# A change to a kernel

A Trainium2 kernel in raw Bass. Each change is traced through the code before it is run; then its result is given, and at the end why.

## The inputs

From the reference program:

~~~python
kernel_name = 'mk_decoder_postln_d2_seqx_r8_5334b3'
~~~

The reference program's inputs, by name, type and shape:

~~~text
x: float32 [16, 128, 256]
ctx_2048: float32 [16, 128, 256]
L0_attn_W: float32 [512, 256]
L0_attn_b: float32 [512]
L0_xattn_ssm_kernel: float32 [16, 256]
L0_xattn_D: float32 [16]
L0_ffn_select_weight: float32 [8, 256, 8]
L0_ffn_select_mean_diff: float32 [8, 256]
L0_ffn_imp_center: float32 [8]
L0_ffn_imp_slope: float32 [8]
L0_ffn_lora_update: float32 [8, 256, 8]
L0_ffn_lora_degen: float32 [8, 256, 8]
L0_ffn_bias_w: float32 [8, 256]
L0_ffn_debias_w: float32 [8, 256]
L1_attn_Wq: float32 [256, 256]
L1_attn_Wk: float32 [64, 256]
L1_attn_Wv: float32 [64, 256]
L1_attn_Wo: float32 [256, 256]
L1_xattn_ln_w: float32 [256]
L1_xattn_ln_b: float32 [256]
L1_xattn_wq: float32 [2048, 256]
L1_xattn_wq_scale: float32 []
L1_xattn_q_in_scale: float32 [256]
L1_xattn_wqx: float32 [2048, 256]
L1_xattn_wqx_scale: float32 []
L1_xattn_qx_in_scale: float32 [256]
L1_xattn_wk: float32 [1024, 256]
L1_xattn_wk_scale: float32 []
L1_xattn_k_in_scale: float32 [256]
L1_xattn_wv: float32 [1024, 256]
L1_xattn_wv_scale: float32 []
L1_xattn_v_in_scale: float32 [256]
L1_xattn_w_kv_x: float32 [2048, 256]
L1_xattn_qln_w: float32 [128]
L1_xattn_qln_b: float32 [128]
L1_xattn_kln_w: float32 [128]
L1_xattn_kln_b: float32 [128]
L1_xattn_qxln_w: float32 [128]
L1_xattn_qxln_b: float32 [128]
L1_xattn_kxln_w: float32 [128]
L1_xattn_kxln_b: float32 [128]
L1_xattn_wproj: float32 [256, 4096]
L1_xattn_proj_w_scale: float32 []
L1_xattn_proj_in_scale: float32 []
L1_xattn_proj_smooth: float32 [4096]
L1_ffn_w_gate: float32 [256, 8]
L1_ffn_w1: float32 [8, 256, 512]
L1_ffn_w3: float32 [8, 256, 512]
L1_ffn_w2: float32 [8, 512, 256]
~~~

## The kernel

This version passes the check below. Parts that the changes do not touch are left out, as marked.

~~~python
import numpy as np
import concourse.bass as bass
from concourse import mybir
from contextlib import ExitStack
F32, F32R, BF16 = mybir.dt.float32, mybir.dt.float32r, mybir.dt.bfloat16
I32, U16 = mybir.dt.int32, mybir.dt.uint16
ACT = mybir.ActivationFunctionType
ALU = mybir.AluOpType
AX = mybir.AxisListType
B, S, C = 16, 128, 256
P = 128
CB = C // P
# ... lines 13 to 20 left out
FW = SEL + UPD + NE0
HQ, HKV, HD = 16, 4, 16
# ... lines 23 to 29 left out
E, I = 8, 512
IB = I // P
SOFTCAP = 30.0
# ... lines 33 to 44 left out
class Links:
    def __init__(self, eng, sem):
        self.eng, self.sem, self.base, self.n, self.i, self.per = eng, sem, 0, 0, None, 0
    def enter(self, i, per):
        self.base, self.n, self.i, self.per = self.base + self.n, 0, i, per
    def leave(self, trips):
        assert self.n == self.per, (self.n, self.per)
        self.base, self.n, self.i = self.base + self.per * trips, 0, None
    def __call__(self, ins):
# ... lines 54 to 56 left out
        self.eng.wait_ge(self.sem, at if self.i is None else self.i * self.per + at)
# ... lines 58 to 85 left out
def build(nc, io, stop=99):
    ctx = ExitStack()
    with ctx:
        held = []
        def sem(name):
            held.append(nc.alloc_semaphore(name=name))
            return held[-1]
        def layer(f, *a, **k):
            f(*a, **k, **args)
            nc.clear_and_free_semaphores(list(held))
            held.clear()
            nc.all_engine_barrier()
        def sbuf(c, name, shape, dt):
            return c.enter_context(nc.sbuf_tensor(name, shape, dt))
        X = sbuf(ctx, "X", [P, B, C], F32)
        XT = sbuf(ctx, "XT", [P, CB, TOK], F32)
# ... lines 102 to 104 left out
        ps = [ctx.enter_context(nc.psum_tensor(f"ps{i}", [P, W512], F32)) for i in range(8)]
        def col(name, k=0):
            a = SMALL[name][0] + k
            return small[:, a:a + 1]
        def cols(name):
# ... lines 110 to 114 left out
        args = dict(nc=nc, io=io, sem=sem, sbuf=sbuf, X=X, XT=XT, small=small, ident=ident, ps=ps,
                    col=col, cols=cols)
        with ExitStack() as conv_ctx:
            ct = sbuf(conv_ctx, "ct", [P, CB, TOK], F32)
            d_ct = nc.alloc_semaphore(name="context_loaded")
            layer(scan_layer, ct, d_ct)
            layer(norm_layer, "n0", from_channels=True)
            layer(conv_layer, ct, d_ct)
        layer(norm_layer, "n1", from_channels=True)
        if stop > 2:
            layer(routed_layer)
        with ExitStack() as quant_ctx:
            quant = Quant(quant_ctx, sbuf) if stop > 3 else None
# ... lines 128 to 134 stand in the diff
                layer(norm_layer, "n3", back=False, stats=row_stats)
            if stop > 4:
                layer(quant_layer, row_stats, quant)
        if stop > 4:
            experts = Experts(ctx, sbuf, nc) if stop > 5 else None
            layer(norm_layer, "n4", experts=experts, stats=row_stats)
        if stop > 5:
            layer(moe_layer, experts)
            layer(norm_layer, "n5", back=False, through=(io["sums"], io["out"]))
            return
        out_done = sem("out_done")
        with nc.Block() as block:
            @block.sync
            def _(sp):
                sp.dma_start(io["out"].rearrange("b t c -> t b c"), X[:, :, :]).then_inc(out_done, 16)
                sp.wait_ge(out_done, 16)
def norm_layer(tag, nc, io, sem, sbuf, X, XT, small, ident, ps, col, cols, from_channels=False,
               back=True, dst=None, eps=LN_EPS, experts=None, affine=None, through=None, stats=None, early=None):
    gate = experts and experts.gate
    dst = X if dst is None else dst
    ctx = ExitStack()
    HB = B // 2
    with ctx:
        st = stats if stats is not None else sbuf(ctx, tag + "_st", [P, B, 6], F32)
# ... lines 159 to 167 left out
        s_cst = sem(tag + "_cst")
# ... lines 169 to 173 left out
        def tile(b):
            if from_channels:
                return ps[b // 2][:, (b % 2) * C:(b % 2 + 1) * C]
            return X[:, b, :]
        with nc.Block() as block:
            if through:
                @block.sync
                def _(sp):
                    halves = [slice(half * HB, half * HB + HB) for half in range(2)]
                    for half, h in enumerate(halves):
                        sp.dma_start(X[:, h, :], through[0][half * HB * P:(half + 1) * HB * P, :].rearrange(
                            "(b p) c -> p b c", p=P)).then_inc(d_in[half], 16)
                    for half, h in enumerate(halves):
                        sp.wait_ge(s_norm, half * BY_DVE + BY_DVE)
                        sp.wait_ge(s_norma, half * 2 + 2)
                        sp.dma_start(through[1][h, :, :].rearrange("b t c -> t b c"), X[:, h, :]).then_inc(d_out, 16)
                    sp.wait_ge(d_out, 32)
# ... lines 191 to 197 stand in the diff
                    sp.dma_start(gate[:, :, :], io["w_gate"].rearrange("(k p) n -> p k n", p=P)).then_inc(d_gate, 16)
                    experts.load_up(sp, io, range(0, E // 2))
            @block.tensor
            def _(pe):
                if from_channels:
                    for b in range(B):
                        for k in range(CB):
                            mm = pe.transpose(tile(b)[:, k * P:(k + 1) * P], XT[:, k, b * S:(b + 1) * S], ident[:, :])
# ... lines 206 to 218 left out
                if gate is not None:
                    pe.wait_ge(d_gate, 16)
                if back:
                    for tg in range(NTG):
# ... lines 223 to 228 left out
                                b = tg * 4 + j
                                mm = pe.transpose(ps[tg * 2 + k][:, j * P:(j + 1) * P],
                                                  dst[:, b, k * P:(k + 1) * P], ident[:, :])
                            mm.then_inc(s_back, 1)
                        if gate is not None and tg:
                            logits(tg - 1)
                    if gate is not None:
                        logits(NTG - 1).then_inc(s_gate, 1)
# ... lines 237 to 242 stand in the diff
                        out, bank = XT[:, k, tg * W512:(tg + 1) * W512], ps[tg * 2 + k][:, :]
                        if affine:
                            ins = act.activation(out, bank, ACT.Identity, bias=col(affine[1], k), scale=col(affine[0], k))
                        else:
                            ins = act.activation(out, bank, ACT.Copy)
                        ins.then_inc(s_free, 1)
                for half in range(2):
                    act.wait_ge(s_shift, half + 1)
                    for b in range(half * HB + BY_DVE, half * HB + HB):
                        act.activation(dst[:, b, :], tile(b), ACT.Identity, bias=shift[:, b:b + 1],
                                       scale=rstd[:, b:b + 1]).then_inc(s_norma, 1)
# ... lines 254 to 257 left out
                if back:
                    act.wait_ge(s_free, NTG * CB)
            @block.gpsimd
            def _(pool):
                pool.memset(power[:, :], -0.5).then_inc(s_cst, 1)
                pool.wait_ge(s_cst, 1)
                for half in range(2):
# ... lines 265 to 270 stand in the diff
                def statistics(half):
                    if through:
                        dve.wait_ge(d_in[half], 16)
                    if stats is None:
                        for b in range(half * HB, half * HB + HB):
                            if from_channels and b % 2 == 0:
                                dve.wait_ge(s_tok, b // 2 + 1)
# ... lines 278 to 301 left out
def scan_layer(ct, d_ct, nc, io, sem, sbuf, X, XT, small, ident, ps, col, cols):
    ctx = ExitStack()
    with ctx:
# ... lines 305 to 310 left out
        s_id, s_mm, s_act, s_zero, s_scan, s_add = (sem("a_" + n) for n in
                                                    ("id", "mm", "act", "zero", "scan", "add"))
        with nc.Block() as block:
# ... lines 314 to 323 left out
            def _(pe):
                pe.wait_ge(d_w, 32)
                for tg in range(NTG):
# ... lines 327 to 329 left out
                    for m in range(4):
# ... lines 331 to 333 left out
                        mm.then_inc(s_mm, 1)
            @block.scalar
            def _(act):
                for tg in range(NTG):
                    if tg >= 2:
                        act.wait_ge(s_scan, 2 * (tg - 1))
                    for m in range(4):
                        act.wait_ge(s_mm, 4 * tg + m + 1)
                        out = (gate if m < CB else val)[:, tg % 2, m % CB, :]
                        act.activation(out, ps[(tg % 2) * 4 + m][:, :], ACT.Sigmoid if m < CB else ACT.Tanh,
                                       bias=col("ab", m)).then_inc(s_act, 1)
            @block.gpsimd
            def _(pool):
                pool.memset(ident[:, :], 0.0).then_inc(s_id, 1)
                pool.wait_ge(s_id, 1)
                pool.affine_select(out=ident[:, :], in_=ident[:, :], compare_op=ALU.not_equal, fill=1.0,
                                   base=0, pattern=[[-1, P]], channel_multiplier=1).then_inc(s_id, 1)
# ... lines 351 to 369 left out
def conv_layer(ct, d_c, nc, io, sem, sbuf, X, XT, small, ident, ps, col, cols):
    ctx = ExitStack()
    with ctx:
# ... lines 373 to 378 left out
        s_rev, s_tz, s_kv, s_mm, s_prod, s_red, s_add = (sem("b_" + n) for n in
# ... lines 380 to 386 left out
        def head(u):
            return u.b * 4 + u.g // 2
        with nc.Block() as block:
            @block.sync
            def _(sp):
                def load(u):
                    if u.g % 2 == 0:
                        if u.before(8):
                            sp.wait_ge(s_mm, u.n - 6)
                        sp.dma_start(tz[:, u.g // 2, :], io["toep"][bass.ds(head(u), 1), :, :].rearrange(
                            "a p n -> (a p) n")).then_inc(d_t[u.g // 2], 16)
# ... lines 398 to 402 left out
            def _(pool):
                pool.memset(rev[:, :], 0.0).then_inc(s_rev, 1)
                pool.wait_ge(s_rev, 1)
                pool.affine_select(out=rev[:, :], in_=rev[:, :], compare_op=ALU.not_equal, fill=1.0,
                                   base=-(P - 1), pattern=[[1, P]], channel_multiplier=1).then_inc(s_rev, 1)
                pool.wait_ge(d_c, 16)
                def products(u):
                    if u.before(2):
                        pool.wait_ge(s_mm, u.n - 1)
# ... lines 412 to 420 left out
            def _(pe):
                def conv(u):
                    pe.wait_ge(s_kv, u.n + 1)
                    if u.g % 2 == 0:
                        pe.wait_ge(s_tz, head(u) + 1)
# ... lines 426 to 430 left out
                    pe.matmul(hi[:, :], t[:, 0:P], kv[:, u.g % 2, 1, :], start=False, stop=True).then_inc(s_mm, 1)
                skewed(pe, CH // 4, 8, [(conv, 0)])
            @block.vector
            def _(dve):
# ... lines 435 to 441 left out
                def queries(u):
                    dve.wait_ge(s_mm, u.n + 1)
                    half = (u.g % 2) * HB
                    for k in range(CB):
                        if u.before(1):
                            dve.wait_ge(s_red, 2 * u.n - 1 + k)
                        q = xt_v[:, k, half:half + HB, bass.ds(head(u) * CD, CD)]
                        dve.tensor_tensor(prod[:, k, :].rearrange("p (b j i) -> p b j i", j=CD, i=CD),
                                          ps[(u.g % 2) * 2 + k][:, :].rearrange("p (b j i) -> p b j i", j=CD, i=CD),
                                          q.unsqueeze(2).to_broadcast([P, HB, CD, CD]), ALU.mult).then_inc(s_prod, 1)
                    for k in range(CB):
                        dve.wait_ge(s_prod, 2 * u.n + 1 + k)
                        o = res_v[:, k, half:half + HB, bass.ds(head(u) * CD, CD)]
                        dve.tensor_reduce(o, prod[:, k, :].rearrange("p (b j i) -> p b j i", j=CD, i=CD),
                                          AX.X, ALU.add).then_inc(s_red, 1)
# ... lines 457 to 460 left out
def routed_layer(nc, io, sem, sbuf, X, XT, small, ident, ps, col, cols):
    ctx = ExitStack()
    with ctx:
# ... lines 464 to 467 left out
        cst = sbuf(ctx, "cst", [P, FW], F32)
# ... lines 469 to 477 left out
        mx = sbuf(ctx, "mx", [P, B], F32)
# ... lines 479 to 485 left out
        s_one, s_pr, s_cm, s_cst, s_mm, s_u, s_z, s_ex, s_mk, s_t, s_te, s_o, s_x, s_link = (
            sem("c_" + n) for n in ("one", "pr", "cm", "cst", "mm", "u", "z", "ex", "mk", "t", "te", "o", "x", "link"))
        def over(a, n):
            return a.unsqueeze(2).to_broadcast([P, B, n])
        with nc.Block() as block:
# ... lines 491 to 512 left out
            def _(pe):
# ... lines 514 to 519 left out
                pe.wait_ge(s_cst, 1)
                for b in range(B):
# ... lines 522 to 524 left out
                    if b % 2:
                        mm.then_inc(s_mm, 1)
# ... lines 527 to 531 left out
                for b in range(B):
                    pe.wait_ge(s_te, b // 4 + 1)
                    if b >= 8 and b % 2 == 0:
                        pe.wait_ge(s_x, b - 6)
                    mm = pe.matmul(ps[4 + (b // 2) % 4][:, (b % 2) * C:(b % 2 + 1) * C], mkt[:, b, :], lw[:, :],
                                   start=True, stop=True)
                    if b % 2:
                        mm.then_inc(s_o, 1)
            @block.scalar
            def _(act):
# ... lines 542 to 545 left out
                act.activation(gt[:, :, :], sc[:, :, :], ACT.Exp, scale=-1.0).then_inc(s_ex, 1)
                for q in range(B // 4):
                    act.wait_ge(s_t, q + 1)
                    act.activation(mkt[:, 4 * q:4 * q + 4, :],
                                   ps[q][0:UPD + NE0, :].rearrange("p (b s) -> p b s", b=4), ACT.Copy).then_inc(s_te, 1)
            @block.vector
            def _(dve):
# ... lines 553 to 563 left out
                dve.tensor_copy(cst[:, :], ps[0][:, 0:FW]).then_inc(s_cst, 1)
                dve.wait_ge(s_cst, 1)
                dve.wait_ge(s_one, 1)
                for q in range(B // 2):
                    dve.wait_ge(s_mm, q + 1)
# ... lines 569 to 577 left out
                mm_ = cst[:, SEL + UPD:FW].unsqueeze(1).to_broadcast([P, B, NE0])
                link(dve.scalar_tensor_tensor(xm[:, :, :], xm[:, :, :], -2.0, mm_, ALU.mult, ALU.add))
                link(dve.tensor_tensor(xm[:, :, :], xm[:, :, :], over(xx[:, :], NE0), ALU.add))
                link(dve.reciprocal(xm[:, :, :], xm[:, :, :]))
                link(dve.tensor_tensor(sc[:, :, :], sc[:, :, :], xm[:, :, :], ALU.mult))
                link(dve.tensor_tensor(sc[:, :, :], sc[:, :, :],
                                       cols("center").unsqueeze(1).to_broadcast([P, B, NE0]), ALU.subtract))
                link(dve.tensor_tensor(sc[:, :, :], sc[:, :, :],
                                       cols("slope").unsqueeze(1).to_broadcast([P, B, NE0]), ALU.mult))
                dve.tensor_scalar(sc[:, :, :], sc[:, :, :], -87.0, None, ALU.max).then_inc(s_z, 1)
                dve.wait_ge(s_ex, 1)
                link(dve.tensor_scalar(gt[:, :, :], gt[:, :, :], 1.0, None, ALU.add))
                link(dve.reciprocal(gt[:, :, :], gt[:, :, :]))
                link(dve.tensor_reduce(mx[:, :], gt[:, :, :], AX.X, ALU.max))
                link(dve.tensor_tensor(eq[:, :, :], gt[:, :, :], over(mx[:, :], NE0), ALU.is_ge))
                link(dve.tensor_tensor(eq[:, :, :], eq[:, :, :],
                                       prio[:, :].unsqueeze(1).to_broadcast([P, B, NE0]), ALU.mult))
                link(dve.tensor_reduce(pm[:, :], eq[:, :, :], AX.X, ALU.max))
                link(dve.tensor_tensor(eq[:, :, :], eq[:, :, :], over(pm[:, :], NE0), ALU.is_equal))
                link(dve.tensor_scalar(keep[:, :], mx[:, :], -1.0, 2.0, ALU.mult, ALU.add))
                link(dve.tensor_tensor(mk[:, :, UPD:UPD + NE0], eq[:, :, :], over(mx[:, :], NE0), ALU.mult))
# ... lines 599 to 604 left out
                for b in range(B):
                    dve.wait_ge(s_o, b // 2 + 1)
                    dve.scalar_tensor_tensor(X[:, b, :], X[:, b, :], keep[:, b:b + 1],
                                             ps[4 + (b // 2) % 4][:, (b % 2) * C:(b % 2 + 1) * C],
                                             ALU.mult, ALU.add).then_inc(s_x, 1)
                dve.wait_ge(s_x, B)
class CausalWeights:
    def __init__(self, ctx, sbuf, nc):
        self.wq = sbuf(ctx, "d_wq", [P, CB, C], F32)
        self.wk = sbuf(ctx, "d_wk", [P, CB, P], F32)
        self.wv = sbuf(ctx, "d_wv", [P, CB, HKV * HD], F32)
# ... lines 616 to 622 stand in the diff
            sp.dma_start(dst[:, :, :], io[name].rearrange("(k p) n -> p k n", p=P)).then_inc(self.loaded, 16)
# ... lines 624 to 629 stand in the diff
def causal_layer(held_weights, row_stats, quant, nc, io, sem, sbuf, X, XT, small, ident, ps, col, cols):
    ctx = ExitStack()
    with ctx:
# ... lines 633 to 645 stand in the diff
        rec = sbuf(ctx, "rec", [P, 2, HKV, QB], F32)
# ... lines 647 to 654 stand in the diff
        def rows(h):
            return slice(h * ROWS, (h + 1) * ROWS)
        def head(u, h):
            return HKV * u.b + h + 1
        def batches(stages):
            for step in range(B + max(lag for _, lag in stages)):
                for stage, lag in stages:
                    if 0 <= step - lag < B:
                        stage(Batch(step - lag))
        with nc.Block() as block:
            @block.sync
            def _(sp):
                weights.load(sp, 0)
# ... lines 668 to 681 stand in the diff
                        pool.tensor_tensor(pr[:, u.par, h, :, :], pr[:, u.par, h, :, :],
                                           rec[:, u.par, h, :].unsqueeze(2).to_broadcast([P, QB, P]), ALU.mult
                                           ).then_inc(s_pn, 1)
                    return stage
                def low(u):
                    i = u.b - 4
                    if 0 <= i < PIECES:
                        weights.low(pool, 0, i)
                    elif PIECES <= i < PIECES + 2:
                        weights.rows_low(pool, 0, i - PIECES)
                batches([(low, 1)] + [(normalise(h), 2) for h in range(HKV)])
# ... lines 693 to 701 stand in the diff
                        pe.wait_ge(s_q, u.b)
                        pe.wait_ge(s_k, u.b)
                        pe.wait_ge(s_v, u.b)
                    for t in range(2):
                        for k in range(CB):
                            pe.matmul(bP[:, t * P:(t + 1) * P], own.wq[:, k, t * P:(t + 1) * P], x[:, k, :],
                                      start=(k == 0), stop=(k == CB - 1))
                    for k in range(CB):
                        pe.matmul(bP[:, KEYS:KEYS + P], own.wk[:, k, :], x[:, k, :], start=(k == 0), stop=(k == CB - 1))
                    for k in range(CB):
                        mm = pe.matmul(bP[:, VALUES:VALUES + HKV * HD], x[:, k, :], own.wv[:, k, :],
                                       start=(k == 0), stop=(k == CB - 1))
                    mm.then_inc(s_mm, 1)
                def masks(heads):
                    def stage(u):
                        for h in heads:
                            if u.b >= 1:
                                pe.wait_ge(s_ex, HKV * (u.b - 1) + h + 1)
                            pe.matmul(bS[h][:, :], identb[:, :], mask[:, :, :].rearrange("p t k -> p (t k)"),
                                      start=True, stop=False)
                    return stage
                def scores(u):
                    pe.wait_ge(s_q, u.b + 1)
                    pe.wait_ge(s_k, u.b + 1)
                    for t in range(2):
                        for h in range(HKV):
                            mm = pe.matmul(bS[h][:, t * C:(t + 1) * C], qt[rows(h), u.par, t, :],
                                           kd[rows(h), u.par, :, :].rearrange("p r k -> p (r k)"), start=False, stop=(t == 1))
                    mm.then_inc(s_s, 1)
                def turn(heads):
                    def stage(u):
                        for h in heads:
                            pe.wait_ge(s_pn, head(u, h))
                            if head(u, h) > 2:
                                pe.wait_ge(s_cp, head(u, h) - 2)
                            for t in range(QB):
                                mm = pe.transpose(bT[h % 2][:, t * P:(t + 1) * P], pr[:, u.par, h, t, :], ident[:, :])
                            mm.then_inc(s_tp, 1)
                    return stage
                def context(u):
                    pe.wait_ge(s_cp, head(u, HKV - 1))
                    if u.b >= 1:
                        pe.wait_ge(s_x, u.b)
                    for r in range(2):
                        for h in range(HKV):
                            mm = pe.matmul(bF[rows(h), 0:C], v[:, u.b % 3, :, :].rearrange("p r n -> p (r n)")[
                                :, r * P + h * ROWS:r * P + (h + 1) * ROWS], pt[:, h, :, r, :], start=(r == 0), stop=(r == 1))
                    mm.then_inc(s_c, 1)
                def out(u):
                    pe.wait_ge(s_cc, u.b + 1)
                    for t in range(2):
                        mm = pe.matmul(bF[:, C:2 * C], cxt[:, u.par, t, :], own.wo[:, t, :], start=(t == 0), stop=(t == 1))
                    mm.then_inc(s_o, 1)
                batches([(scores, 2), (turn((2, 3)), 3), (project, 0), (context, 3), (turn((0,)), 2), (masks((0,)), 1), (out, 3),
# ... lines 756 to 776 stand in the diff
                                   bP[:, VALUES:VALUES + HKV * HD].rearrange("p (h d) -> p h d", h=HKV).unsqueeze(1)
# ... lines 778 to 787 stand in the diff
                def high(u):
                    i = u.b - 4
                    if 0 <= i < PIECES:
# ... lines 791 to 809 stand in the diff
                        dve.wait_ge(s_s, u.b - 1)
                    dve.tensor_tensor(kd[:, u.par, :, :], bP[:, KEYS:KEYS + P].unsqueeze(1).to_broadcast([P, 2, P]),
                                      side1[:, :].unsqueeze(2).to_broadcast([P, 2, P]), ALU.mult).then_inc(s_k, 1)
# ... lines 813 to 820 stand in the diff
                        dve.wait_ge(s_ex, head(u, h))
                        if u.b >= 2:
                            dve.wait_ge(s_pn, HKV * (u.b - 2) + h + 1)
                        dve.reciprocal(rec[:, u.par, h, :], tot[:, u.par, h, :]).then_inc(s_rc, 1)
                    return stage
                def turned(h):
                    def stage(u):
                        dve.wait_ge(s_tp, head(u, h))
                        if u.b >= 1:
                            dve.wait_ge(s_c, u.b)
                        dve.tensor_copy(pt[:, h, :, :, :].rearrange("p t r s -> p (t r s)"), bT[h % 2][:, :]).then_inc(s_cp, 1)
                    return stage
                def context(u):
                    dve.wait_ge(s_c, u.b + 1)
                    if u.b >= 2:
                        dve.wait_ge(s_o, u.b - 1)
                    dve.tensor_copy(cxt[:, u.par, :, :].rearrange("p t s -> p (t s)"), bF[:, 0:C]).then_inc(s_cc, 1)
                def residual(u):
                    dve.wait_ge(s_o, u.b + 1)
                    dve.tensor_tensor(X[:, u.b, :], X[:, u.b, :], bF[:, C:2 * C], ALU.add).then_inc(s_x, 1)
                def statistics(u):
# ... lines 842 to 850 stand in the diff
    total = sbuf(ctx, "head_sums", [P, 2, PIECES, 4], F32)
    for w in range(2 * PAIRS):
        cross, p = divmod(w, PAIRS)
        act.dma_start(st[:, w, :, :], io["wcross" if cross else "wself"][2 * p:2 * p + 2, :, :].rearrange(
            "g (k p) n -> p (g k) n", p=P)).then_inc(d_raw[w], 16)
    for j, (si, sw) in enumerate((("sq", "wsq"), ("sk", "wsk"), ("sv", "wsv"), ("sqx", "wsqx"))):
        act.activation(fold[:, j, :], cols(si), ACT.Copy, scale=col(sw)).then_inc(s_fold, 1)
    act.wait_ge(s_fold, 4)
    heads = [(i, h) for i in range(PIECES) for h in range(4 if i < CB else 2)]
    for w in range(2 * PAIRS):
        cross = w // PAIRS
        act.wait_ge(d_raw[w], 16)
        for i, h in heads:
            x = st[:, w, i, h * D:(h + 1) * D]
            j = 1 if i >= CB else 3 if cross else 0
            scale = 1.0 if cross and i >= CB else fold[:, j, i % CB:i % CB + 1]
            act.activation(x, x, ACT.Copy, scale=scale, accum_out=total[:, w % 2, i, h:h + 1]).then_inc(s_sum, 1)
        for i in range(CB, PIECES):
            if not cross:
                x = st[:, w, i, 2 * D:UW]
                act.activation(x, x, ACT.Copy, scale=fold[:, 2, i % CB:i % CB + 1]).then_inc(s_shift, 1)
        act.wait_ge(s_sum, len(heads) * (w + 1))
        act.activation(total[:, w % 2, 0:CB, :], total[:, w % 2, 0:CB, :], ACT.Copy, scale=-1.0 / D).then_inc(s_mean, 1)
        act.activation(total[:, w % 2, CB:PIECES, 0:2], total[:, w % 2, CB:PIECES, 0:2], ACT.Copy, scale=-1.0 / D
# ... lines 875 to 882 left out
class Weights:
    def __init__(self, tag, quant, first, io, sem, sbuf, ctx):
        self.quant, self.first, self.io = quant, first, io
# ... lines 886 to 895 left out
    def load(self, sp, w):
        if w > self.first:
            sp.wait_ge(self.s_lo, self.count(w - 1, PIECES - 1))
        sp.dma_start(self.st[:, :, :], self.io["centred"][w, :, :, :]).then_inc(self.d_w, 16)
# ... lines 900 to 905 left out
    def high(self, act, w, i):
        act.wait_ge(self.d_w, 16 * (w - self.first) + 16)
        act.activation(self.quant.whi[:, w % 2, i // CB, i % CB, :], self.raw(w, i), ACT.Copy).then_inc(self.s_hi, 1)
    def low(self, pool, w, i):
        pool.wait_ge(self.s_hi, self.count(w, i))
        pool.tensor_tensor(self.quant.wlo[:, w % 2, i // CB, i % CB, :], self.raw(w, i),
                           self.quant.whi[:, w % 2, i // CB, i % CB, :].bitcast(F32), ALU.subtract).then_inc(self.s_lo, 1)
    def rows_high(self, act, w, i):
        act.wait_ge(self.d_p, 16 * (w - self.first) + 16)
        act.activation(self.quant.phi[:, w % 2, i, :, :], self.raw_rows(w, i), ACT.Copy).then_inc(self.s_phi, 1)
    def rows_low(self, pool, w, i):
        pool.wait_ge(self.s_phi, self.count(w, i, 2))
        pool.tensor_tensor(self.quant.plo[:, w % 2, i, :, :], self.raw_rows(w, i),
                           self.quant.phi[:, w % 2, i, :, :].bitcast(F32), ALU.subtract).then_inc(self.s_plo, 1)
class Quant:
# ... lines 921 to 929 left out
    def constants(self, dve, col, cols):
        for j, si in enumerate(("sq", "sk", "sv", "sqx")):
            dve.reciprocal(self.inv[:, j, :], cols(si))
        dve.reciprocal(self.invsm[:, :], cols("smooth"))
        dve.tensor_scalar(self.pscale[:, :], col("pin"), col("pw"), None, ALU.mult)
        for h, names in enumerate((("qw", "qb", "kw", "kb"), ("qxw", "qxb", "kxw", "kxb"))):
            for j, name in enumerate(names):
                k = (float(D) ** -0.5 if j < 2 else 1.0) * (1.0 if j % 2 else float(D) ** 0.5)
                ins = dve.tensor_scalar(self.aff[:, h, j:j + 1], col(name), k, None, ALU.mult)
        return ins
def quant_layer(row_stats, quant, nc, io, sem, sbuf, **args):
    args = dict(nc=nc, io=io, sem=sem, sbuf=sbuf, **args)
    XT, cols, col = args["XT"], args["cols"], args["col"]
    ctx = ExitStack()
# ... lines 944 to 951 left out
def round_codes(ctx, xq, quant, nc, io, sem, sbuf, X, XT, small, ident, ps, col, cols):
# ... lines 953 to 967 left out
    with nc.Block() as block:
        @block.gpsimd
        def _(pool):
# ... lines 971 to 973 left out
            for sign, eye in ((1.0, plus), (-1.0, minus)):
                pool.affine_select(out=eye[:, :], in_=eye[:, :], compare_op=ALU.not_equal, fill=sign,
                                   base=0, pattern=[[-1, P]], channel_multiplier=1).then_inc(s_signs, 1)
# ... lines 977 to 991 left out
        def _(act):
            def scaled(n):
                if n >= 3:
                    act.wait_ge(s_z, (n - 2) * TILES)
                act.activation(y[:, n % 3, :], XT[:, n % CB, :], ACT.Copy,
                               scale=quant.inv[:, n // CB, n % CB:n % CB + 1]).then_inc(s_y, 1)
            scaled(0)
            scaled(1)
            for n in range(N):
                if n + 2 < N:
                    scaled(n + 2)
                for q in range(BY_ACT):
                    act.wait_ge(s_z, n * TILES + q + 1)
                    act.activation(code(n, q), bank(n, q), ACT.Copy).then_inc(s_acted, 1)
# ... lines 1006 to 1037 left out
        self.slot, self.par, self.place = self.w % 2, n % 2, n % 4
# ... lines 1039 to 1044 left out
def attention(xq, row_stats, quant, nc, io, sem, sbuf, X, XT, small, ident, ps, col, cols):
    ctx = ExitStack()
    QW = 2 * D
    HEADS = 4
# ... lines 1049 to 1054 left out
    with ctx:
        weights = Weights("aw_", quant, 1, io, sem, sbuf, ctx)
# ... lines 1057 to 1067 left out
        neg = sbuf(ctx, "neg_", [P, 2, HEADS], F32)
# ... lines 1069 to 1078 left out
        (s_cst, s_chi, s_clo, s_q, s_kv, s_stat, s_var, s_rstd, s_qn, s_kvn, s_tq, s_tk, s_qt, s_kt, s_sc, s_neg,
         s_ex, s_rec, s_pn, s_tp, s_pt, s_o, s_y, s_yc, s_p2, s_m, s_t, s_z, s_w, s_x) = (sem(f"u_{n}") for n in names)
        bQ, bKV, bTQ, bTK, bS, bR, bO, bW = ps
        def columns(j, b):
            return xq[:, j, :, b * S:(b + 1) * S]
        def context(u, after):
# ... lines 1085 to 1089 left out
        with nc.Block() as block:
# ... lines 1091 to 1106 left out
            def _(pe):
                pe.wait_ge(s_cst, 3)
                def queries(u):
                    if u.n >= 1:
                        pe.wait_ge(s_qn, u.n)
                    if u.w and u.b == 0:
                        pe.wait_ge(weights.s_lo, weights.count(u.w, CB - 1))
                    x = columns(CROSS if u.cross else 0, u.b)
                    for k in range(CB):
                        pe.matmul(bQ[:, :], x[:, k, :], whi[:, u.slot, 0, k, :], start=(k == 0), stop=False)
                        mm = pe.matmul(bQ[:, :], x[:, k, :], wlo[:, u.slot, 0, k, :], start=False, stop=(k == CB - 1))
                    mm.then_inc(s_q, 1)
# ... lines 1119 to 1153 left out
                def scores(u):
                    pe.wait_ge(s_qt, u.n + 1)
                    pe.wait_ge(s_kt, u.n + 1)
                    if u.n >= 1:
                        pe.wait_ge(s_ex, u.n)
# ... lines 1159 to 1162 left out
                def turn_p(u):
                    pe.wait_ge(s_pn, u.n + 1)
# ... lines 1165 to 1168 left out
                    mm.then_inc(s_tp, 1)
                def values(u):
                    pe.wait_ge(s_pt, u.n + 1)
                    if u.n >= 1:
                        pe.wait_ge(s_y, u.n)
                    for w in range(2):
                        two = slice(w * 2 * S, (w + 1) * 2 * S)
                        mm = pe.matmul(bO[:, two], kvn[:, u.place, 2 + w, :], pt[:, u.par, two], start=True, stop=True)
                    mm.then_inc(s_o, 1)
                def output(u):
                    pe.wait_ge(s_z, u.n + 1)
                    if u.n >= 1:
                        pe.wait_ge(s_x, u.n)
# ... lines 1182 to 1191 left out
            def _(act):
                def context_high(u):
# ... lines 1194 to 1198 left out
                    act.activation(columns(CHI, b), raw[:, b % 4, :, :], ACT.Copy).then_inc(s_chi, 1)
# ... lines 1200 to 1210 left out
                def turned_q(u):
# ... lines 1212 to 1215 left out
                    act.activation(qkt[:, u.par, 0:HEADS, :], bTQ[:, :].rearrange("p (h s) -> p h s", h=HEADS),
                                   ACT.Identity, bias=a[:, 1:2], scale=a[:, 0:1]).then_inc(s_qt, 1)
                def turned_k(u):
# ... lines 1219 to 1222 left out
                    act.activation(qkt[:, u.par, HEADS:HEADS + 2, :], bTK[:, 0:2 * S].rearrange("p (h s) -> p h s", h=2),
                                   ACT.Identity, bias=a[:, 3:4], scale=a[:, 2:3]).then_inc(s_kt, 1)
                def exps(u):
                    act.wait_ge(s_neg, u.n + 1)
                    if u.n >= 2:
                        act.wait_ge(s_tp, u.n - 1)
# ... lines 1229 to 1231 left out
                    ins.then_inc(s_ex, 1)
                def turned_p(u):
                    act.wait_ge(s_tp, u.n + 1)
                    if u.n >= 2:
                        act.wait_ge(s_o, u.n - 1)
                    act.activation(pt[:, u.par, :], bR[:, :], ACT.Copy).then_inc(s_pt, 1)
                def scaled(u):
                    act.wait_ge(s_o, u.n + 1)
                    if u.n >= 2:
                        act.wait_ge(s_t, u.n - 1)
                    for h in range(HEADS):
                        head = HEADS * u.w + h
                        ins = act.activation(y[:, u.par, h * S:(h + 1) * S], bO[:, h * S:(h + 1) * S], ACT.Copy,
                                             scale=invsm[:, head:head + 1])
# ... lines 1246 to 1248 left out
            def _(pool):
                pool.memset(half[:, :], -0.5).then_inc(s_cst, 1)
                pool.memset(rstd[:, :, :], 1.0).then_inc(s_cst, 1)
                pool.memset(deps[:, :], D * LN_EPS).then_inc(s_cst, 1)
                pool.wait_ge(s_cst, 3)
# ... lines 1254 to 1280 left out
                def normalise(u):
                    pool.wait_ge(s_rec, u.n + 1)
                    pool.tensor_tensor(pr[:, u.par, :, :], pr[:, u.par, :, :],
                                       rec[:, u.par, :].unsqueeze(2).to_broadcast([P, HEADS, S]), ALU.mult).then_inc(s_pn, 1)
# ... lines 1285 to 1291 left out
            def _(dve):
                dve.wait_ge(s_cst, 3)
                def query_statistics(u):
                    dve.wait_ge(s_q, u.n + 1)
# ... lines 1296 to 1310 left out
                def apply_kv(u):
                    dve.wait_ge(s_rstd, u.n + 1)
                    if u.n >= 4:
                        dve.wait_ge(s_o, u.n - 3)
                    dve.tensor_tensor(kvn[:, u.place, :, :], bKV[:, :].rearrange("p (h d) -> p h d", h=HEADS),
                                      rstd[:, u.par, 4:8].unsqueeze(2).to_broadcast([P, HEADS, D]), ALU.mult).then_inc(s_kvn, 1)
                def maxima(u):
                    dve.wait_ge(s_sc, u.n + 1)
                    if u.n >= 2:
                        dve.wait_ge(s_ex, u.n - 1)
                    dve.tensor_reduce(neg[:, u.par, :], bS[:, :].rearrange("p (h s) -> p h s", h=HEADS),
                                      AX.X, ALU.max, negate=True).then_inc(s_neg, 1)
                def reciprocals(u):
                    dve.wait_ge(s_ex, u.n + 1)
                    if u.n >= 2:
                        dve.wait_ge(s_pn, u.n - 1)
                    dve.reciprocal(rec[:, u.par, :], tot[:, u.par, :]).then_inc(s_rec, 1)
# ... lines 1328 to 1342 left out
                def residual(u):
                    dve.wait_ge(s_w, u.n + 1)
                    dve.scalar_tensor_tensor(X[:, u.b, :], bW[:, 0:C], pscale[:, 0:1], X[:, u.b, :], ALU.mult, ALU.add
                                             ).then_inc(s_x, 1)
# ... lines 1347 to 1356 left out
        self.high = sbuf(ctx, "w_high", [P, 2, E, 2 * I], F32R)
# ... lines 1358 to 1371 left out
def moe_layer(experts, nc, io, sem, sbuf, X, XT, small, ident, ps, col, cols):
    ctx = ExitStack()
    NT = moe_tiles()
    low, high, w2 = experts.low, experts.high, experts.w2
# ... lines 1376 to 1378 left out
    with ctx:
# ... lines 1380 to 1388 left out
        lg, ex, p_, one, two, mask, pos, count, all_ones, tri, ones, past = buf
# ... lines 1390 to 1399 left out
        mx = sbuf(ctx, "f_mx", [P, B], F32)
# ... lines 1401 to 1405 left out
        base = sbuf(ctx, "f_base", [P, E], F32)
# ... lines 1407 to 1418 left out
        PER, PEEL = 3, 2
# ... lines 1420 to 1422 left out
        with nc.Block() as block:
            @block.sync
            def _(sp):
# ... lines 1426 to 1430 left out
                def load(u):
                    if u.before(XB):
                        sp.wait_ge(d_add, 16 * (u.n - XB + 1))
                    sp.dma_start(xin[:, slot(u), :], sorted_x[bass.ds(u.n * P, P), :]).then_inc(d_x[slot(u)], 16)
# ... lines 1435 to 1437 left out
            def _(pe):
# ... lines 1439 to 1446 left out
                loaded = [pe.alloc_register(f"expert{i}") for i in range(PER + 1)]
# ... lines 1448 to 1494 left out
            def _(act):
                act.activation(lg[:, :, :], ps[0][:, 0:B * E].rearrange("p (b e) -> p b e", e=E), ACT.Tanh,
                               scale=1.0 / SOFTCAP).then_inc(s_th, 1)
# ... lines 1498 to 1524 left out
            def _(pool):
# ... lines 1526 to 1537 left out
                pool.affine_select(out=tri[:, :], in_=tri[:, :], compare_op=ALU.is_ge, fill=0.0,
                                   base=-1, pattern=[[1, P]], channel_multiplier=-1).then_inc(s_cst, 1)
# ... lines 1540 to 1648 left out
def _launch_arrays(i):
    f = np.float32
    a = {k: np.asarray(v) for k, v in i.items()}
    io = {}
# ... lines 1653 to 1663 left out
    ctx = a["ctx_2048"].reshape(TOK, C)
# ... lines 1665 to 1673 left out
    QB, PAD = HQ // HKV, P // HKV
    wq = np.zeros((C, QB, HKV, PAD), f)
    wq[..., :HD] = a["L1_attn_Wq"].reshape(HKV, QB, HD, C).transpose(3, 1, 0, 2)
    wk = np.zeros((C, HKV, PAD), f)
# ... lines 1678 to 1682 left out
    side = lambda w: w.reshape(w.shape[0], -1, C)
# ... lines 1684 to 1686 left out
        io[name] = np.stack([even, odd], axis=1).reshape(G, C, UW)
# ... lines 1688 to 1698 left out
    io = {k: nc.dram_tensor(k + "_dram", v.shape, mybir.dt.from_np(v.dtype), kind="ExternalInput").ap()
          for k, v in arrays.items()}
# ... lines 1701 to 1704 left out
~~~

## The check

Each version is built for the chip and then run in the instruction-level simulator with its race detector on. The run must end, and the outputs must be finite and agree with the reference within bounds. A version can fail by a data race, a semaphore race, a deadlock, NaN or inf, wrong values, a read of memory that it has not written, or a refusal by the build. The simulator fills memory that was never written with NaN and refuses most reads of bytes that still belong to an earlier tile.

## Change 1, to the kernel above

~~~diff
--- before.py
+++ after.py
@@ -128,7 +128,7 @@
             with ExitStack() as causal_ctx:
                 causal = CausalWeights(causal_ctx, sbuf, nc) if stop > 3 else None
                 if stop > 2:
-                    layer(norm_layer, "n2", early=causal and (lambda sp: causal.load(sp, io)))
+                    layer(norm_layer, "n2", early=causal)
                 if stop > 3:
                     layer(causal_layer, causal, row_stats, quant)
             if stop > 3:
@@ -191,7 +191,7 @@
             if early is not None:
                 @block.sync
                 def _(sp):
-                    early(sp)
+                    early.load(sp, io)
             if gate is not None:
                 @block.sync
                 def _(sp):
@@ -237,6 +237,8 @@
                         pe.wait_ge(s_gate, 1)
             @block.scalar
             def _(act):
+                if early is not None:
+                    early.pack(act)
                 def evacuate(tg):
                     for k in range(CB):
                         act.wait_ge(s_back, tg * 2 + k + 1)
@@ -265,6 +267,8 @@
                     h = slice(half * HB, half * HB + HB)
                     pool.wait_ge(s_var, half + 1)
                     pool.tensor_tensor(rstd[:, h], var[:, h], power[:, h], ALU.pow).then_inc(s_rstd, 1)
+                if early is not None:
+                    early.fill(pool)
             @block.vector
             def _(dve):
                 link = Links(dve, s_link)
@@ -616,7 +620,11 @@
         self.wo = sbuf(ctx, "d_wo", [P, 2, C], F32)
         self.wide_q = sbuf(ctx, "wide_q", [P, CB, HQ // HKV * P], F32)
         self.wide_k = sbuf(ctx, "wide_k", [P, CB, P], F32)
-        self.loaded = nc.alloc_semaphore(name="causal_loaded")
+        self.identb = sbuf(ctx, "identb", [P, P], BF16)
+        self.mask = sbuf(ctx, "mask", [P, HQ // HKV, P], BF16)
+        self.v = sbuf(ctx, "d_v", [P, 3, 2, P + HD], F32)
+        self.loaded, self.packed, self.zeroed, self.filled = (
+            nc.alloc_semaphore(name="causal_" + n) for n in ("loaded", "packed", "zeroed", "filled"))
         self.LOADS = 16 * (3 + HKV)
     def load(self, sp, io):
         for name, dst in (("d_wq", self.wide_q), ("d_wk", self.wide_k), ("d_wv", self.wv)):
@@ -624,6 +632,26 @@
         for h in range(HKV):
             sp.dma_start(self.wo[h * 32:(h + 1) * 32, :, :],
                          io["d_wo"][h * 64:(h + 1) * 64, :].rearrange("(t r) n -> r t n", r=32)).then_inc(self.loaded, 16)
+    def pack(self, act):
+        act.wait_ge(self.loaded, self.LOADS)
+        for k in range(CB):
+            for r in range(2):
+                wide = self.wide_q[:, k, :].rearrange("p (t r h s) -> p r t h s", t=2, r=2, h=HKV)[:, r, :, :, 0:HD]
+                act.activation(self.wq[:, k, :].rearrange("p (t h r d) -> p r t h d", t=2, h=HKV, r=2)[:, r, :, :, :],
+                               wide, ACT.Copy).then_inc(self.packed, 1)
+        for r in range(2):
+            act.activation(self.wk[:, :, :].rearrange("p k (h r d) -> p r k h d", h=HKV, r=2)[:, r, :, :, :],
+                           self.wide_k[:, :, :].rearrange("p k (h s) -> p k h s", h=HKV)[:, :, :, 0:HD],
+                           ACT.Copy).then_inc(self.packed, 1)
+    def fill(self, pool):
+        pool.memset(self.v[:, :, :, :], 0.0).then_inc(self.zeroed, 1)
+        pool.memset(self.mask[:, :, :], 0.0).then_inc(self.zeroed, 1)
+        pool.memset(self.identb[:, :], 0.0).then_inc(self.zeroed, 1)
+        pool.wait_ge(self.zeroed, 3)
+        pool.affine_select(out=self.mask[:, :, :], in_=self.mask[:, :, :], compare_op=ALU.is_ge, fill=-1e30,
+                           base=0, pattern=[[0, HQ // HKV], [-1, P]], channel_multiplier=1).then_inc(self.filled, 1)
+        pool.affine_select(out=self.identb[:, :], in_=self.identb[:, :], compare_op=ALU.not_equal, fill=1.0,
+                           base=0, pattern=[[-1, P]], channel_multiplier=1).then_inc(self.filled, 1)
 class Batch:
     def __init__(self, b):
         self.b, self.n, self.par = b, b, b % 2
@@ -633,13 +661,11 @@
         QB = HQ // HKV
         ROWS = P // HKV
         own = held_weights
-        identb = sbuf(ctx, "identb", [P, P], BF16)
-        mask = sbuf(ctx, "mask", [P, QB, P], BF16)
+        identb, mask, v = own.identb, own.mask, own.v
         side = sbuf(ctx, "side", [P, 2, HKV], F32)
         side1 = sbuf(ctx, "side1", [P, 2], F32)
         qt = sbuf(ctx, "qt_", [P, 2, 2, P], F32)
         kd = sbuf(ctx, "kd", [P, 2, 2, P], F32)
-        v = sbuf(ctx, "d_v", [P, 3, 2, P + HD], F32)
         neg = sbuf(ctx, "neg", [P, 2, HKV, QB], F32)
         pr = sbuf(ctx, "d_pr", [P, 2, HKV, QB, P], F32)
         tot = sbuf(ctx, "d_tot", [P, 2, HKV, QB], F32)
@@ -647,8 +673,8 @@
         pt = sbuf(ctx, "pt_", [P, HKV, 2, 2, P], F32)
         cxt = sbuf(ctx, "cxt", [P, 2, 2, P], F32)
         weights = Weights("sw_", quant, 0, io, sem, sbuf, ctx)
-        (s_cst, s_v0, s_wq, s_wk, s_side, s_mm, s_k, s_q, s_v, s_s, s_mx, s_ex, s_rc, s_pn, s_tp, s_cp, s_c, s_cc, s_o,
-         s_x) = (sem("d_" + n) for n in ("cst", "v0", "wq", "wk", "side", "mm", "k", "q", "v", "s", "mx", "ex", "rc", "pn",
+        (s_side, s_mm, s_k, s_q, s_v, s_s, s_mx, s_ex, s_rc, s_pn, s_tp, s_cp, s_c, s_cc, s_o,
+         s_x) = (sem("d_" + n) for n in ("side", "mm", "k", "q", "v", "s", "mx", "ex", "rc", "pn",
                                          "tp", "cp", "c", "cc", "o", "x"))
         bP, bS, bT, bF = ps[0], ps[1:5], ps[5:7], ps[7]
         KEYS, VALUES = C, C + P
@@ -668,14 +694,6 @@
                 weights.load_rows(sp, 0)
             @block.gpsimd
             def _(pool):
-                pool.memset(v[:, :, :, :], 0.0).then_inc(s_v0, 1)
-                pool.memset(mask[:, :, :], 0.0).then_inc(s_cst, 1)
-                pool.memset(identb[:, :], 0.0).then_inc(s_cst, 1)
-                pool.wait_ge(s_cst, 2)
-                pool.affine_select(out=mask[:, :, :], in_=mask[:, :, :], compare_op=ALU.is_ge, fill=-1e30,
-                                   base=0, pattern=[[0, QB], [-1, P]], channel_multiplier=1).then_inc(s_cst, 1)
-                pool.affine_select(out=identb[:, :], in_=identb[:, :], compare_op=ALU.not_equal, fill=1.0,
-                                   base=0, pattern=[[-1, P]], channel_multiplier=1).then_inc(s_cst, 1)
                 def normalise(h):
                     def stage(u):
                         pool.wait_ge(s_rc, head(u, h))
@@ -693,9 +711,8 @@
             @block.tensor
             def _(pe):
                 pe.wait_ge(own.loaded, own.LOADS)
-                pe.wait_ge(s_wq, 4)
-                pe.wait_ge(s_wk, 2)
-                pe.wait_ge(s_cst, 4)
+                pe.wait_ge(own.packed, 6)
+                pe.wait_ge(own.filled, 2)
                 def project(u):
                     x = XT[:, :, u.b * S:(u.b + 1) * S]
                     if u.b >= 1:
@@ -756,21 +773,10 @@
                          (turn((1,)), 2), (masks((1, 2, 3)), 1)])
             @block.scalar
             def _(act):
-                act.wait_ge(own.loaded, own.LOADS)
-                for k in range(CB):
-                    for r in range(2):
-                        wide = own.wide_q[:, k, :].rearrange("p (t r h s) -> p r t h s", t=2, r=2, h=HKV)[:, r, :, :, 0:HD]
-                        act.activation(own.wq[:, k, :].rearrange("p (t h r d) -> p r t h d", t=2, h=HKV, r=2)[:, r, :, :, :],
-                                       wide, ACT.Copy).then_inc(s_wq, 1)
-                act.wait_ge(s_v0, 1)
-                def queries(u):
+                act.wait_ge(own.zeroed, 3)
+                def values(u):
                     act.wait_ge(s_mm, u.b + 1)
-                    act.wait_ge(s_k, u.b + 1)
-                    if u.b >= 2:
-                        act.wait_ge(s_s, u.b - 1)
-                    act.activation(qt[:, u.par, :, :].rearrange("p t s -> p (t s)"), bP[:, 0:C], ACT.Copy,
-                                   scale=float(HD) ** -0.5).then_inc(s_q, 1)
-                def values(u):
+                    act.wait_ge(s_q, u.b + 1)
                     if u.b >= 3:
                         act.wait_ge(s_c, u.b - 2)
                     act.activation(v[:, u.b % 3, :, 0:P].rearrange("p r (h s) -> p r h s", h=HKV)[:, :, :, 0:HD],
@@ -778,10 +784,12 @@
                                    .to_broadcast([P, 2, HKV, HD]), ACT.Copy).then_inc(s_v, 1)
                 def exps(u):
                     for h in range(HKV):
-                        act.wait_ge(s_mx, head(u, h))
+                        act.wait_ge(s_mx, (HKV + 1) * u.b + h + (1 if h == 0 else 2))
                         if u.b >= 2:
                             act.wait_ge(s_tp, HKV * (u.b - 2) + h + 1)
                         for t in range(QB):
+                            if h == 0 and t == 2:
+                                act.wait_ge(s_mx, (HKV + 1) * u.b + 2)
                             ins = act.activation(pr[:, u.par, h, t, :], bS[h][:, t * P:(t + 1) * P], ACT.Exp,
                                                  bias=neg[:, u.par, h, t:t + 1], accum_out=tot[:, u.par, h, t:t + 1])
                         ins.then_inc(s_ex, 1)
@@ -791,19 +799,20 @@
                         weights.high(act, 0, i)
                     elif PIECES <= i < PIECES + 2:
                         weights.rows_high(act, 0, i - PIECES)
-                batches([(queries, 1), (values, 1), (high, 1), (exps, 2)])
+                batches([(values, 1), (high, 1), (exps, 2)])
             @block.vector
             def _(dve):
                 dve.tensor_reduce(side[:, :, :], ident[:, :].rearrange("p (h r d) -> p r h d", h=HKV, r=2), AX.X, ALU.add
                                   ).then_inc(s_side, 1)
                 dve.wait_ge(s_side, 1)
                 dve.tensor_reduce(side1[:, :], side[:, :, :], AX.X, ALU.add).then_inc(s_side, 1)
-                dve.wait_ge(own.loaded, own.LOADS)
-                for r in range(2):
-                    dve.tensor_copy(own.wk[:, :, :].rearrange("p k (h r d) -> p r k h d", h=HKV, r=2)[:, r, :, :, :],
-                                    own.wide_k[:, :, :].rearrange("p k (h s) -> p k h s", h=HKV)[:, :, :, 0:HD]
-                                    ).then_inc(s_wk, 1)
+                quant.constants(dve, col, cols)
                 dve.wait_ge(s_side, 2)
+                def queries(u):
+                    if u.b >= 2:
+                        dve.wait_ge(s_s, u.b - 1)
+                    dve.tensor_scalar(qt[:, u.par, :, :].rearrange("p t s -> p (t s)"), bP[:, 0:C], float(HD) ** -0.5, None,
+                                      ALU.mult).then_inc(s_q, 1)
                 def keys(u):
                     dve.wait_ge(s_mm, u.b + 1)
                     if u.b >= 2:
@@ -813,8 +822,9 @@
                 def maximum(h):
                     def stage(u):
                         dve.wait_ge(s_s, u.b + 1)
-                        dve.tensor_reduce(neg[:, u.par, h, :], bS[h][:, :].rearrange("p (t k) -> p t k", t=QB),
-                                          AX.X, ALU.max, negate=True).then_inc(s_mx, 1)
+                        for t in ((0, 2), (2, QB)) if h == 0 else ((0, QB),):
+                            dve.tensor_reduce(neg[:, u.par, h, t[0]:t[1]], bS[h][:, t[0] * P:t[1] * P].rearrange(
+                                "p (t k) -> p t k", k=P), AX.X, ALU.max, negate=True).then_inc(s_mx, 1)
                     return stage
                 def reciprocal(h):
                     def stage(u):
@@ -842,9 +852,8 @@
                     dve.wait_ge(s_x, u.b + 1)
                     dve.bn_stats(row_stats[:, u.b, :], X[:, u.b, :])
                 batches([(maximum(0), 2), (turned(2), 3), (maximum(1), 2), (turned(3), 3), (maximum(2), 2), (reciprocal(0), 2),
-                         (maximum(3), 2), (keys, 0), (reciprocal(1), 2), (context, 3), (turned(0), 2), (reciprocal(2), 2),
+                         (maximum(3), 2), (keys, 0), (queries, 0), (reciprocal(1), 2), (context, 3), (turned(0), 2), (reciprocal(2), 2),
                          (residual, 3), (statistics, 3), (turned(1), 2), (reciprocal(3), 2)])
-                quant.constants(dve, col, cols)
 def centre_weights(ctx, act, d_raw, d_centred, s_sum, s_mean, s_shift, s_fold, io, sbuf, col, cols):
     st = sbuf(ctx, "raw_weights", [P, 2 * PAIRS, PIECES, UW], F32)
     fold = sbuf(ctx, "fold", [P, 4, CB], F32)
~~~

### Trace

1. The hunks, in order.
- `layer(norm_layer, "n2", early=causal)` passes the object, and sync calls `early.load(sp, io)`.
- norm_layer: the scalar block starts with `early.pack(act)`. The gpsimd block ends with `early.fill(pool)`.
- CausalWeights: gains `identb`, `mask`, `v` and semaphores `packed`, `zeroed`, `filled`. `pack` writes `wq` and `wk`; `fill` writes `v`, `mask` and `identb`.
- causal_layer: takes the three buffers from `own` and drops `s_cst, s_v0, s_wq, s_wk`. The pool setup goes.
- PE: waits `packed` 6 and `filled` 2.
- ACT: `queries` is removed and `values` waits `s_q`. `exps` has new `s_mx` counts, with a second wait at `h == 0 and t == 2`.
- DVE: the `wk` copies go, `quant.constants` comes first, and `queries` is added on bP. `maximum(0)` becomes two reductions of bank bS[0].

2. Does `pack` wait for its data? `load` issues three DMAs for wide_q, wide_k and wv, then HKV = 4 for wo. That is 7·16 = 112, and `LOADS = 16 * (3 + HKV)` is 112. Sync waits for nothing before them, so ACT is only delayed in n2. `pack` increments 2·2 for wq and 2 for wk, six in all, matching `pe.wait_ge(own.packed, 6)`. The wk copy is p, k, h, d on both sides, fp32 in SBUF, 2·4·16 elements each. ACT may read and write that. Closed.

3. Does `fill` order its steps? Three memsets on different buffers raise `zeroed` to 3, and `pool.wait_ge(self.zeroed, 3)` precedes both selects. The Trainium skill on GPSIMD says consecutive Pool instructions are no barrier between cores; this wait covers that. `filled` reaches 2, which PE awaits before the masks read `mask` and `identb`. In causal_layer ACT writes into `v` after `act.wait_ge(own.zeroed, 3)`. The rest of `v` was zeroed by the full memset. PE reads `v` after `s_c`-side waits that follow ACT's writes, and it waits `filled`, which follows `zeroed`. Closed.

4. Are the new semaphores cleared by `layer`? It clears `list(held)`, filled only by `sem(...)`. The new ones come from `nc.alloc_semaphore`, as `loaded` did, so their counts survive n2. The removed semaphores s_cst, s_v0, s_wq and s_wk have no remaining waits in the shown diff: PE's three waits and ACT's one are replaced, and DVE had none. With `stop <= 3`, `causal` is None and both guards skip. The moved buffers total 3456 + 1024 + 256 = 4736 bytes per partition. causal_layer holds the same sum as before, and n2 adds only its own tiles.

5. `queries` on DVE. `keys(u)` waits `s_mm >= u+1` just before it in the same step, and DVE is a strict FIFO. So bP[:, 0:C] is finished. It waits `s_s >= u-1`, meaning scores(u-2) is done, before overwriting qt[:, u.par]. At u=0 and 1 no wait is needed. At u=2, `s_s >= 1` covers scores(0). At u=15, `s_s >= 14` covers scores(13). Source in PSUM, output in SBUF, fp32, immediate scale: legal.

6. Who shares bP? `values(u)` on ACT reads the VALUES columns after `s_q >= u+1`, which follows both DVE reads of that bank. project(u+1) waits `s_q`, `s_k` and `s_v` at u+1. The accesses are therefore PE, DVE, DVE, ACT, PE in series. The `s_q` wait serves only the bank, since `values` does not touch qt. The old `queries` waited `s_k` for the same purpose.

7. Can the schedule lock? At step n PE runs scores(n-2), which needs `s_q`, `s_k` at n-1 from DVE step n-2. It then runs turn((2,3))(n-3), needing reciprocals from DVE step n-1. project(n) needs `s_v >= n`, from values(n-1) at ACT step n. That needs `s_q >= n`, DVE step n-1. ACT step n-1 exps(n-3) needs maxima of DVE step n-1, ahead of it. DVE step n meets keys(n) only after maximum(0..3)(n-2) and reciprocal(0)(n-2). ACT can reach exps(n-2) after values(n-1). No cycle.

8. Do the `s_mx` counts hold? Each batch adds 2 + 1 + 1 + 1 = 5 = HKV+1. The DVE list keeps the order maximum 0, 1, 2, 3. For u=0: h=0 waits 1 and then 2 at t=2, h=1 waits 3, h=2 waits 4, h=3 waits 5. For u=7: 36, 37, 38, 39, 40. For u=15: 76 to 80. The bytes of `neg` read by t = 0, 1 are written by the first reduction, and t = 2, 3 by the second. So the values are right.

9. Is bank bS[0] also exclusive? For h=0 DVE issues two reductions:
`for t in ((0, 2), (2, QB)) if h == 0 else ((0, QB),):`
The first reads columns 0..255 and increments `s_mx` to 5u+1. The second reads columns 256..511 and increments to 5u+2. Both are in one [P, 512] fp32 tile, 2 KiB, one bank, all four quadrants. ACT waits `s_mx >= 5u+1` and runs the exponentials of t = 0 and t = 1 on `bS[0][:, t * P:(t + 1) * P]`. The wait for 5u+2 stands only before t = 2. For u=0, ACT reads bS[0] columns 0..127 once `s_mx` is 1, while the second DVE reduction is just starting on the same bank. Its 256 elements take about 267 ns at one per cycle.

10. Does anything else order them? The second reduction has no wait on ACT; the next wait from ACT to DVE is `reciprocal(0)` on `s_ex`, later. ACT's two reads have no other wait on DVE. At u >= 2 `s_tp` at 4(u-2)+1 concerns an older batch. So the pair is unordered in every batch. The columns are disjoint, but the Trainium skill's PSUM page says that ScalarE read with VectorE read on one bank and quadrant raises a collision, disjoint columns included. It says colliding readers mostly get wrong data. The passing code kept the full maximum before any exponential of that bank.

11. The remaining places. masks((0,)) for the next batch waits `s_ex`, whose last exponential follows the 5u+2 wait, so PE does not meet the second reduction. `quant.constants` reads `small` and writes quant buffers never read here by DVE. Its instructions have no chained reads: `pscale` and `aff` come from `col`, `inv` and `invsm` from `cols`. Later layers are behind the barrier.

12. Weighing. Setup, counts, queue order and buffer lifetimes close. The one open fault is the overlap on bS[0]: the second half of `maximum(0)` on DVE against exponentials t = 0, 1 on ACT, possible from batch 0. The doubt left is whether the detector reports two reads of one bank; the serial waits on bP in step 6 point to yes. The forecast is a PSUM bank conflict, reported as a data race.

Verdict before the run: it fails with a data race (chance of passing: 22 in 100).

### Result

The version failed with a data race.

~~~text
PsumBankConflict: PSUM bank conflict (core 0): Activation READ(ps1) and the earlier DVE READ(ps1) both use PSUM bank 1, partitions 0-31, and nothing orders them: the earlier instruction is DVE instruction #357 and engine Activation is only synchronized with DVE instructions through #356.
Prior Instruction I-3900 : DVE TensorReduce out=[dt.float32@neg_set+2:[[32, 128], [1, 2]]] in=[dt.float32@ps1_set+256:[[512, 128], [128, 2], [1, 128]]] op=AluOpType.max axis=AxisListType.X negate=True  update:S[d_mx]++1
Current Instruction I-3414 : ACT Activation wait:S[d_mx]>=1 out=[dt.float32@d_pr_set:[[4096, 128], [1, 128]], dt.float32@d_tot_set:[[32, 128], [1, 1]]] in=[dt.float32@ps1_set:[[512, 128], [1, 128]], dt.float32@neg_set:[[32, 128], [1, 1]], 1, 0] func=ActivationFunctionType.Exp 
~~~

## Trying a fix

Steps 9 and 10 name this fault: ps1 is `bS[0]`, DVE #357 at `ps1_set+256` is the second reduction, and Activation's `d_mx` at 1 covers only #356. Every exponential of the bank has to wait for count `(HKV + 1) * u.b + 2`.

~~~diff
--- before.py
+++ after.py
@@ -785,10 +785,8 @@
                 def exps(u):
                     for h in range(HKV):
-                        act.wait_ge(s_mx, (HKV + 1) * u.b + h + (1 if h == 0 else 2))
+                        act.wait_ge(s_mx, (HKV + 1) * u.b + h + 2)
                         if u.b >= 2:
                             act.wait_ge(s_tp, HKV * (u.b - 2) + h + 1)
                         for t in range(QB):
-                            if h == 0 and t == 2:
-                                act.wait_ge(s_mx, (HKV + 1) * u.b + 2)
                             ins = act.activation(pr[:, u.par, h, t, :], bS[h][:, t * P:(t + 1) * P], ACT.Exp,
                                                  bias=neg[:, u.par, h, t:t + 1], accum_out=tot[:, u.par, h, t:t + 1])
~~~

With five increments a batch, the waits become 5u+2 to 5u+5, so both reductions of `bS[0]` are complete before its first exponential. The two reductions stand side by side on DVE with no wait on ACT between them, so the later wait adds no cycle. The moved setup, the bP order and the buffer lifetimes closed in the trace. What remains is a second fault hidden by this early stop, perhaps in lines left out. Chance of passing: 88 in 100.

The patched version passed the check.

The pass bears out that the missing order was that of the first exponentials of `bS[0]` after the second reduction, and the patch leaves the rest of change 1 in place; the patched version was not run on a chip. The patch cures the fault. It gives up the early start of the exponentials t = 0 and t = 1 beside the second reduction, so the split of `maximum(0)` no longer lets ACT begin sooner. The printed lines show no second place to mend.

## Why change 1 failed

The deciding rule is the Trainium skill's PSUM page: two engines on one bank and one 32-partition quadrant must be ordered, reads included. Before the change one reduction took the whole bank, and `act.wait_ge(s_mx, head(u, h))` waited for it. A chip would be harmed where the reads overlap: the page measured `PSUM_COLLISION`, mostly with wrong data. Whether and how often the two reads would overlap in this kernel on a chip was not measured.

The trace in hindsight. The forecast of the trace was right. Steps 9 and 10 decided it.

Step 3 is false in "PE reads `v` after `s_c`-side waits that follow ACT's writes". PE's `context` waits on `s_cp` and `s_x`. What orders it after `values` is `pe.wait_ge(s_v, u.b)` in `project`, and for the last batch the chain `s_ex`, `s_rc`, `s_pn`, `s_tp`, `s_cp`. Its conclusion still stands. Step 1 is loose in "`quant.constants` comes first": the call stands after the two `side` reductions and before the batches. Step 4 leaves out the gpsimd block's `pool.wait_ge(s_cst, 2)`, which the diff also removes. Neither changes the outcome.

The result settles the doubt in step 12: the detector does report two reads of one bank. The patched version passed with the rest of change 1 in place, which fits the closures in steps 2 to 7 as far as the simulator checks them. It keeps the five increments a batch of step 8 and all its counts but the first of each batch, 5u+1, which no longer appears in a wait.

To carry over. When a reduction of one PSUM bank is split so that another engine can start on the finished half, check order by bank and 32-partition quadrant, not by columns: the PSUM page counts two reads from ScalarE and VectorE as a collision.
